# A change to a kernel

A Trainium2 kernel in raw Bass. Each change is traced through the code before it is run; then its result is given, and at the end why.

## The inputs

The reference program's inputs, by name, type and shape:

~~~text
L0_attn_x: float32 [8, 512, 256]
L0_attn_w_qkv: float32 [256, 768]
L0_attn_w_out: float32 [256, 256]
L0_attn_decay_param: float32 [16]
L0_ffn_router_w: float32 [32, 256]
L0_ffn_router_b: float32 [32]
L0_ffn_gate_w: float32 [32, 192, 256]
L0_ffn_up_w: float32 [32, 192, 256]
L0_ffn_down_w: float32 [32, 256, 192]
L0_ffn_shared_gate_w: float32 [192, 256]
L0_ffn_shared_up_w: float32 [192, 256]
L0_ffn_shared_down_w: float32 [256, 192]
~~~

## The kernel

This version passes the check below. Parts that the changes do not touch are left out, as marked.

~~~python
import concourse.bass as bass
from concourse import mybir
from contextlib import ExitStack
def moe_block(nc, x, w_qkv, w_out, decay_param, router_w, router_b, gate_w, up_w, down_w,
              shared_gate_w, shared_up_w, shared_down_w, w_late, out):
    f32, f16, i32, u32 = mybir.dt.float32, mybir.dt.float16, mybir.dt.int32, mybir.dt.uint32
    ALU = mybir.AluOpType
    ACT = mybir.ActivationFunctionType
    AX = mybir.AxisListType
    P = 128
    NB, S, H = x.shape
    T = NB * S
    NT = T // P
    TS = S // P
    HC = H // P
    HEADS = decay_param.shape[0]
    D = H // HEADS
    E, I, _ = gate_w.shape
    K = 4
# ... lines 20 to 22 left out
    GU = 2 * I
    GUW = HC * 2 * GU
    DNW = 4 * H
    EW = GUW + DNW
    NE = E + 1
    PREP = 3
    EARLY = PREP * NB
    ROUTED = T * K // P + E - 1
    TILES = NT + ROUTED
# ... lines 32 to 37 left out
    ROW = 2 * H + 32
    ID_AT, SHARE_AT, EXP_AT = 2 * H, 2 * H + 8, 2 * H + 16
# ... lines 40 to 42 left out
    with ctx:
# ... lines 44 to 47 left out
        def sem(name):
            return ctx.enter_context(nc.semaphore(name))
# ... lines 50 to 52 left out
        acc = [nc.dram_tensor(f"acc{n}_scratch", [T + P, H], f32, kind="Internal").ap() for n in range(ACCS)]
# ... lines 54 to 61 left out
        W = sb("W", [P, NE * EW], f16)
        LATE = (NE - EARLY) * EW // 2
        late = W[:, EARLY * EW:NE * EW].bitcast(f32)
        ARENA = 8448
        arena = sb("arena", [P, ARENA], f32)[:, :]
        def carver(region, size):
            at = [0]
            def carve(words):
                a = at[0]
                at[0] += words
                assert at[0] <= size, (at[0], size)
                return region[:, a:at[0]]
            return carve
        carve = carver(late, LATE)
        xnT = carve(HC * S).rearrange("p (c t) -> p c t", c=HC)
        wqkv_sb = carve(HC * 3 * H).rearrange("p (c n) -> p c n", c=HC)
        wout_sb = carve(HC * H).rearrange("p (c n) -> p c n", c=HC)
        kv = [carve(S) for _ in range(HC)]
        kphi = [carve(S) for _ in range(HC)]
        qks = [carve(S) for _ in range(HC)]
        qphi = [carve(S) for _ in range(HC)]
        ksum = [carve(S) for _ in range(HC)]
        kvsum = [carve(S) for _ in range(HC)]
        attn_words = carve(HC * S)
        attnT = attn_words.rearrange("p (c t) -> p c t", c=HC)
        rden_rows = attn_words.rearrange("p (j h) -> p j h", j=TS)
        xn = carve(TS * H).rearrange("p (j h) -> p j h", j=TS)
        blockones_at = carve(P)
        rden = carve(TS * HEADS)
        carve = carver(arena, ARENA)
        gu_nat = carve(PREP * 3 * H).rearrange("p (e m h) -> p e m h", e=PREP, m=3)
        dn_nat = carve(PREP * HC * (I + IC)).rearrange("p (e c i) -> p e c i", e=PREP, c=HC)
        row_words = carve(TS * H).rearrange("p (j h) -> p j h", j=TS)
        rows = row_words.bitcast(f16)
        x_sb = [carve(TS * H).rearrange("p (j h) -> p j h", j=TS) for _ in range(2)]
# ... lines 97 to 106 stand in the diff
        counts, tiles, tile_end = carve(E), carve(E), carve(E)
        at_end, step_up = carve(E), carve(E)
        ended = [carve(E) for _ in range(2)]
        half_word = carve(I)
        matched, share, token = carve(DEEP * K), carve(DEEP), carve(DEEP).bitcast(i32)
        STAGED = PREP * (3 * H + HC * (I + IC))
        carve = carver(arena[:, STAGED:], ARENA - STAGED)
        y_sb = [carve(H) for _ in range(ROUND)]
        xg_words = [carve(ROW // 2) for _ in range(XG)]
        xg = [words.bitcast(f16) for words in xg_words]
        xT = [carve(H).bitcast(f16).rearrange("p (s c t) -> p s c t", s=2, c=HC) for _ in range(2)]
        gate = carve(I)
        act32 = [carve(I) for _ in range(2)]
        halves = [words.bitcast(f16) for words in (half_word, carve(I))]
        aT = [carve(3 * P // 2).bitcast(f16).rearrange("p (n t) -> p n t", n=3) for _ in range(2)]
        sums = [[W[:, 2 * H * TS * (ACCS * b + n):2 * H * TS * (ACCS * b + n + 1)].bitcast(f32).rearrange("p (j h) -> p j h", j=TS)
# ... lines 123 to 136 left out
        before = sb("before", [P, P], f16)
# ... lines 138 to 144 left out
        picks = sb("picks", [P, TS * K * E], f16)
# ... lines 146 to 148 left out
        rank = sb("rank", [P, TS * K], f32)
        dest = sb("dest", [P, K * NT], i32)
# ... lines 151 to 153 left out
        payload = sb("payload", [P, TS * (ROW // 2 - H)], f32)[:, :].rearrange("p (j w) -> p j w", j=TS)
        ids = payload[:, :, 0:1].bitcast(i32)
        shares = payload[:, :, SHARE_AT // 2 - H:SHARE_AT // 2 - H + K]
        row_experts = payload[:, :, EXP_AT // 2 - H:EXP_AT // 2 - H + K]
# ... lines 158 to 175 left out
        psX = [psT[0][:, 0:H].bitcast(f16), psT[1][:, 0:H].bitcast(f16)]
# ... lines 177 to 179 left out
        psY = [psD[:, 0, 0:H], psD[:, 1, 0:H]]
# ... lines 181 to 217 left out
        top_done = sem("top_done")
        topi_done = sem("topi_done")
        prep_transposed = sem("prep_transposed")
        prep_hi = sem("prep_hi")
        prep_lo = sem("prep_lo")
        ids_made, route_made = sem("ids_made"), sem("route_made")
        share_shifted, share_exp, share_done = sem("share_shifted"), sem("share_exp"), sem("share_done")
        exps_done, picks_made, taken_done, seen_done = sem("exps_done"), sem("picks_made"), sem("taken_done"), sem("seen_done")
        rank_ready, picks_ranked, rank_done, dest_done = sem("rank_ready"), sem("picks_ranked"), sem("rank_done"), sem("dest_done")
        pay_stored = sem("pay_stored")
        list_loaded = [sem(f"list_loaded{n}") for n in range(LISTS)]
        rows_listed = [sem(f"rows_listed{n}") for n in range(LISTS)]
        dump_stored, zeros_made, zeros_stored = sem("dump_stored"), sem("zeros_made"), sem("zeros_stored")
# ... lines 231 to 237 stand in the diff
        y_stored = [sem(f"y_stored{c}") for c in range(ROUND)]
        x_turned, xT_done, share_picked, token_copied = sem("x_turned"), sem("xT_done"), sem("share_picked"), sem("token_copied")
        gu_ready, silu_done, a_done = sem("gu_ready"), sem("silu_done"), sem("a_done")
        a_hi_done, a_split = sem("a_hi_done"), sem("a_split")
        a_turned, aT_done = sem("a_turned"), sem("aT_done")
        y_ready, y_done = sem("y_ready"), sem("y_done")
        sums_loaded = [sem(f"sums_loaded{b}") for b in range(NB)]
        pairs_added, sums_added, out_stored = sem("pairs_added"), sem("sums_added"), sem("out_stored")
        block = ctx.enter_context(nc.Block())
        def shared_tile(t):
            return 0 <= t < NT
        def routed_tile(t):
            return NT <= t < TILES
        def a_tile(t):
# ... lines 252 to 260 stand in the diff
                return y_kept[t % ROUND], 16 * (t // ROUND + 1)
            return y_stored[t % ROUND], 16 * ((t - NT) // ROUND + 1)
        class Step:
            def __init__(self, b):
                self.b = b
                self.past, self.before, self.now, self.after = 2 <= b, 1 <= b <= NB, b < NB, b < NB - 1
        def steps(do):
            for b in range(NB + 1):
                do(Step(b))
        def wait_apart(eng, semaphore, value):
            eng.wait_ge(semaphore, value)
            nc.vector.memset(carrier[:, :], 0.0)
        SLOTS = [("prep", n) for n in range(6)] \
            + [("xn2", j) for j in range(TS)] + [("prep", n) for n in range(6, 9)]
        assert len(SLOTS) == 13
        ORDER = [("rank", 0)] + SLOTS
# ... lines 277 to 288 left out
        def wait_bank(eng, kind, n, st):
            at = ORDER.index((kind, n))
            for b in range(st.b, -1, -1):
                for other in reversed(ORDER[:at] if b == st.b else ORDER):
# ... lines 293 to 295 left out
        def load_experts(eng, b):
# ... lines 297 to 300 left out
                                 (shared_up_w[0:P - IC], gu_nat[IC:P, 0, 1]), (shared_up_w[P - IC:I], gu_nat[:, 0, 2]),
                                 (shared_down_w.rearrange("(c p) i -> p c i", p=P), dn_nat[:, 0, :, 0:I]),
                                 (shared_down_w[:, P:I].rearrange("(c p) i -> p c i", p=P), dn_nat[:, 0, :, I:I + IC])):
                    eng.dma_start(dst, src).then_inc(wstage_loaded, 16)
            e = PREP * b - 1 + q0
            which = slice(e, e + PREP - q0)
            for src, dst in ((gate_w[which, 0:P], gu_nat[:, q0:PREP, 0]), (gate_w[which, P:I], gu_nat[0:IC, q0:PREP, 1]),
                             (up_w[which, 0:P - IC], gu_nat[IC:P, q0:PREP, 1]), (up_w[which, P - IC:I], gu_nat[:, q0:PREP, 2])):
                eng.dma_start(dst, src.rearrange("e p h -> p e h")).then_inc(wstage_loaded, 16)
            for q in range(q0, PREP):
                down = down_w[e + q - q0]
                eng.dma_start(dn_nat[:, q, :, 0:I], down.rearrange("(c p) i -> p c i", p=P)).then_inc(wstage_loaded, 16)
                eng.dma_start(dn_nat[:, q, :, I:I + IC], down[:, P:I].rearrange("(c p) i -> p c i", p=P)).then_inc(wstage_loaded, 16)
# ... lines 314 to 321 stand in the diff
            row_at = [[sp.alloc_register(f"row_at{half}_{n}") for n in range(BATCH)] for half in range(2)]
            row_of = [0] * TILES
            def rows_of(batch):
# ... lines 325 to 334 stand in the diff
                    sp.wait_ge(x_turned, t - XG + 1)
                    if routed_tile(t - XG):
                        sp.wait_ge(share_picked, t - XG - NT + 1)
                if shared_tile(t):
                    sp.dma_start(xg_words[c][:, 0:H], xrow_tiles[t][:, 0:H]).then_inc(xg_loaded[c], 16)
                else:
                    if t == NT:
                        for j in range(NT - LISTS, NT):
                            sp.wait_ge(*listed(j))
                        sp.wait_ge(pads_listed, 16 * E)
                    if (t - NT) % BATCH == 0:
                        rows_of((t - NT) // BATCH)
                    sp.dma_start(xg_words[c], xlist[bass.ds(row_of[t], P)]).then_inc(xg_loaded[c], 16)
# ... lines 348 to 355 left out
            def store_payload(b):
                sp.wait_ge(ids_made, b + 1)
                sp.wait_ge(share_done, b + 1)
                sp.dma_start(xrow_v[b][:, :, H:ROW // 2], payload).then_inc(pay_stored, 16)
            FIRST = XG
            def load_list(j):
                if j >= LISTS:
                    sp.wait_ge(*listed(j - LISTS))
                if j == 0:
                    sp.wait_ge(pad_stored, 16)
                sp.wait_ge(xrow_stored, 16 * (j // TS + 1))
                sp.wait_ge(pay_stored, 16 * (j // TS + 1))
                sp.dma_start(list_row[j % LISTS][:, :], xrow_tiles[j]).then_inc(list_loaded[j % LISTS], 16)
# ... lines 369 to 380 stand in the diff
                    sp.wait_ge(x1_done, 2 * b)
                    sp.dma_start(x1_v[b - 1], x1_sb).then_inc(x1_stored, 16)
                    sp.wait_ge(split_done, 2 * b)
                    sp.dma_start(xrow_v[b - 1][:, :, 0:H], row_words).then_inc(xrow_stored, 16)
                if st.now:
                    if not st.before:
                        sp.wait_ge(setup_mm, 1)
                    sp.dma_start(x1_sb, xv[b]).then_inc(residual_loaded, 16)
                if b == 1:
                    sp.wait_ge(pads_made, 1)
                    sp.dma_start(pad_block, pad_row).then_inc(pad_stored, 16)
                    sp.wait_ge(pad_stored, 16)
# ... lines 393 to 404 stand in the diff
                if b == 0:
# ... lines 406 to 428 stand in the diff
                for n in range(ACCS):
                    sp.dma_start(sums[b][n], acc_v[n][b]).then_inc(sums_loaded[b], 16)
            for b in range(NB):
                sp.wait_ge(sums_added, b + 1)
                sp.dma_start(out_v[b], sums[b][0]).then_inc(out_stored, 16)
            sp.wait_ge(out_stored, 16 * NB)
        def w_halves(e, part):
# ... lines 436 to 448 stand in the diff
            nc.gpsimd.memset(row_words, 0.0).then_inc(zeros_made, 1)
            nc.gpsimd.memset(headsel, 0.0).then_inc(setup_pool, 1)
            nc.gpsimd.memset(ones_row, 1.0).then_inc(consts_made, 1)
            nc.gpsimd.memset(mhalf[:, :], -0.5).then_inc(consts_made, 1)
            nc.gpsimd.memset(eps[:, :], LN_EPS).then_inc(consts_made, 1)
            pool.wait_ge(setup_pool, 2)
            nc.gpsimd.affine_select(out=ident32[:, :], in_=ident32[:, :], compare_op=ALU.not_equal, fill=1.0,
                                    base=0, pattern=[[-1, P]], channel_multiplier=1).then_inc(consts_made, 1)
            hv = headsel.rearrange("p (h d) -> p h d", d=D)
            nc.gpsimd.affine_select(out=hv, in_=hv, compare_op=ALU.not_equal, fill=1.0,
                                    base=0, pattern=[[-1, HEADS], [0, D]], channel_multiplier=1).then_inc(consts_made, 1)
            pool.wait_ge(consts_made, 5)
            nc.gpsimd.tensor_copy(ident16[:, :], ident32[:, :]).then_inc(consts_made, 1)
# ... lines 462 to 473 left out
            nc.gpsimd.memset(pad_row, 0.0).then_inc(setup_pool, 1)
            pool.wait_ge(setup_pool, 6)
            nc.gpsimd.iota(pad_row[:, ID_AT // 2:ID_AT // 2 + 1].bitcast(i32), [[0, 1]], base=T, channel_multiplier=1).then_inc(pads_made, 1)
            def k_sum_product(b, c):
                pool.wait_ge(qphi_done, HC * b + c + 1)
                pool.wait_ge(ksum_done, HC * b + c + 1)
                nc.gpsimd.tensor_tensor(qks[c], qphi[c], ksum[c], ALU.mult).then_inc(qks_done, 1)
            def kv_sum_product(b, c):
                pool.wait_ge(kvsum_done, HC * b + c + 1)
                nc.gpsimd.tensor_tensor(kvsum[c], qphi[c], kvsum[c], ALU.mult).then_inc(qkv_done, 1)
            def root(n, b):
                pool.wait_ge(ln_aggr[n], TS * b + TS)
# ... lines 486 to 497 stand in the diff
                if b >= 1:
                    pool.wait_ge(pay_stored, 16 * b)
                nc.gpsimd.iota(ids, [[P, TS], [0, 1]], base=P * TS * b, channel_multiplier=1).then_inc(ids_made, 1)
# ... lines 501 to 537 stand in the diff
            for t in range(NT - ROUND, NT):
                pool.wait_ge(*y_sent(t))
            for t in range(NT, TILES):
                pool.wait_ge(token_copied, t - NT + 1)
                pool.wait_ge(y_done, t + 1)
                if t - ACCS >= NT:
                    pool.wait_ge(*y_sent(t - ACCS))
                nc.gpsimd.indirect_dma_start(acc[t % ACCS][:, :], bass.IndirectOffsetOnAxis(ap=token[:, (t - NT) % DEEP:(t - NT) % DEEP + 1], axis=0),
                                             y_sb[t % ROUND], None, compute_op=ALU.add).then_inc(y_stored[t % ROUND], 16)
        @block.scalar
        def _(act):
            act.dma_start(decay_in[:, :], decay_param.rearrange("(h o) -> h o", o=1)).then_inc(consts_loaded, 16)
            act.dma_start(rb_row, router_b.rearrange("(o e) -> o e", o=1)).then_inc(consts_loaded, 16)
# ... lines 551 to 553 left out
            nc.scalar.activation(decay[:, :], psT[0][:, 0:HC], ACT.Exp, scale=-1.0).then_inc(setup_act, 1)
            nc.scalar.activation(blockones, psT[1][:, 0:P], ACT.Copy).then_inc(setup_act, 1)
            nc.scalar.activation(rb[:, :], psV[:, 0:E], ACT.Copy).then_inc(setup_act, 1)
            nc.scalar.activation(rwT[:, :, 0, :], psD[:, 0, 0:HC * E].rearrange("p (c e) -> p c e", c=HC), ACT.Copy).then_inc(setup_act, 1)
            def act_tile(t):
                if t == 0:
                    share_out(NB - 1)
                if a_tile(t):
# ... lines 562 to 564 left out
                    nc.scalar.activation(gate, psG[t % 2][:, 0:I], ACT.Silu, scale=1 / WS).then_inc(silu_done, 1)
                if a_tile(t - 1):
                    u = (t - 1) % 2
                    act.wait_ge(a_turned, t)
                    nc.scalar.activation(aT[u].rearrange("p n t -> p (n t)"), psA[u], ACT.Copy).then_inc(aT_done, 1)
                if a_tile(t):
                    act.wait_ge(a_done, t + 1)
                    nc.scalar.activation(halves[t % 2][:, 0:I], act32[t % 2], ACT.Copy).then_inc(a_hi_done, 1)
                if a_tile(t - 2):
                    if t == 2:
                        act.wait_ge(xrow_stored, 16 * NB)
                    act.wait_ge(y_ready, t - 1)
                    if t - 2 >= ROUND:
                        act.wait_ge(*y_sent(t - 2 - ROUND))
                    if routed_tile(t - 2):
                        act.wait_ge(share_picked, t - 2 - NT + 1)
# ... lines 581 to 596 stand in the diff
            def xn_out(b):
                for c in range(HC):
                    act.wait_ge(xn_transposed, HC * b + c + 1)
                    nc.scalar.activation(xnT[:, c, :], psN[c][:, :], ACT.Copy).then_inc(xnT_ready, 1)
            def rows_hi(b, h):
                act.wait_ge(xn2_ready, TS * b + 2 * h + 2)
                nc.scalar.activation(rows[:, 2 * h:2 * h + 2, 0:H], xn2[:, 2 * h:2 * h + 2], ACT.Copy).then_inc(hi_done, 1)
            def prep_out(b, n):
                act.wait_ge(prep_transposed, 9 * b + n + 1)
                dst, _, width = w_halves(PREP * b + n // 3, n % 3)
                nc.scalar.activation(dst, bank_of("prep", n)[:, 0:width], ACT.Copy, scale=WS).then_inc(prep_hi, 1)
            def k_parts(b, c):
                act.wait_ge(k_ready, HC * b + c + 1)
                nc.scalar.activation(kv[c], psK[:, :], ACT.Exp)
                nc.scalar.activation(kphi[c], psK[:, :], ACT.Relu).then_inc(k_acted, 1)
            def q_parts(b, c):
                act.wait_ge(q_ready, HC * b + c + 1)
                nc.scalar.activation(qks[c], psQ[:, :], ACT.Exp)
                nc.scalar.activation(qphi[c], psQ[:, :], ACT.Relu).then_inc(q_acted, 1)
            def step(st):
                b = st.b
                if st.now:
                    k_parts(b, 0)
                if st.before:
                    act.wait_ge(den_inverted, b)
                    nc.scalar.activation(attn_words.rearrange("p (n d) -> p n d", d=D), rden[:, :].unsqueeze(2).to_broadcast([P, TS * HEADS, D]), ACT.Copy).then_inc(rden_spread, 1)
                if st.now:
# ... lines 624 to 629 stand in the diff
                    prep_out(b, 0)
                    q_parts(b, 1)
                    prep_out(b, 1)
                    prep_out(b, 2)
                if b + 2 < NB:
                    act.wait_ge(xn_ready, TS * (b + 1))
                    act.dma_start(x_sb[b % 2], xv[b + 2]).then_inc(x_loaded[b % 2], 16)
                if st.before:
                    if b == 1:
                        act.wait_ge(zeros_stored, 16 * (NB + 1))
                    else:
                        act.wait_ge(xrow_stored, 16 * (b - 1))
                    rows_hi(b - 1, 0)
# ... lines 643 to 651 left out
                if st.before:
                    for j in range(TS):
                        act.wait_ge(xn2_transposed, TS * (b - 1) + j + 1)
                        nc.scalar.activation(xT2[j % 2].rearrange("p s c t -> p (s c t)"),
                                             bank_of("xn2", j)[:, 0:H].bitcast(f16), ACT.Copy).then_inc(xT2_ready, 1)
# ... lines 657 to 664 left out
        def _(dve):
# ... lines 666 to 674 left out
            for j in range(TS):
                nc.vector.tensor_scalar(xn[:, j], x_sb[0][:, j], mv[0][:, j, 0:1], rstd[0][:, j:j + 1],
                                        ALU.subtract, ALU.mult).then_inc(xn_ready, 1)
            dve.wait_ge(setup_act, 4)
            nc.vector.tensor_scalar(decay[:, :], decay[:, :], 1.0, None, ALU.add).then_inc(setup_dve, 1)
            nc.vector.tensor_tensor(rwT[:, :, 1, :], psD[:, 0, 0:HC * E].rearrange("p (c e) -> p c e", c=HC),
                                    rwT[:, :, 0, :], ALU.subtract).then_inc(setup_dve, 1)
# ... lines 682 to 685 left out
            def norm(n, dst, src, b, done):
                dve.wait_ge(ln_rstd[n], b + 1)
                for j in range(TS):
                    nc.vector.tensor_scalar(dst[:, j], src[:, j], mv[n][:, j, 0:1], rstd[n][:, j:j + 1],
                                            ALU.subtract, ALU.mult).then_inc(done, 1)
            def phi(b, c):
# ... lines 692 to 697 left out
                nc.vector.tensor_tensor_scan(ksum[c], decay[:, c:c + 1].to_broadcast([P, S]), kphi[c], 0.0, ALU.mult, ALU.add).then_inc(ksum_done, 1)
            def k_times_v(b, c):
# ... lines 700 to 702 left out
                nc.vector.tensor_tensor(kv[c], psV[:, :], kphi[c], ALU.mult).then_inc(kv_done, 1)
            def kv_sum(b, c):
                dve.wait_ge(kv_done, HC * b + c + 1)
                nc.vector.tensor_tensor_scan(kvsum[c], decay[:, c:c + 1].to_broadcast([P, S]), kv[c], 0.0, ALU.mult, ALU.add).then_inc(kvsum_done, 1)
            def prep_out(b, n):
                dve.wait_ge(prep_hi, 9 * b + n + 1)
                hi, dst, width = w_halves(PREP * b + n // 3, n % 3)
                nc.vector.scalar_tensor_tensor(dst, bank_of("prep", n)[:, 0:width], WS, hi, ALU.mult, ALU.subtract).then_inc(prep_lo, 1)
            def step(st):
# ... lines 712 to 723 left out
                if st.before:
                    for c in range(HC):
# ... lines 726 to 728 left out
                        nc.vector.tensor_tensor(attnT[:, c, :], kvsum[c], psD[:, c, :], ALU.mult).then_inc(attn_done, 1)
# ... lines 730 to 734 left out
                if st.before:
                    for h in range(2):
# ... lines 737 to 739 left out
                        nc.vector.tensor_tensor(x1_sb[:, 2 * h:2 * h + 2], psD[:, h, :].rearrange("p (j h) -> p j h", h=H),
# ... lines 741 to 747 left out
                    dve.wait_ge(xn_transposed, HC * b + HC)
                    norm(0, xn, x_sb[(b + 1) % 2], b + 1, xn_ready)
                if st.now:
                    kv_sum(b, 0)
                if st.now:
                    for n in range(3):
                        prep_out(b, n)
                if st.before:
                    dve.wait_ge(x1_stored, 16 * b)
                    norm(1, xn2, x1_sb, b - 1, xn2_ready)
                if st.now:
                    for n in range(3, 6):
                        prep_out(b, n)
# ... lines 761 to 766 stand in the diff
                                            rb[:, :].unsqueeze(1).to_broadcast([P, TS, E]), ALU.add).then_inc(logits_done, 1)
                if st.now:
                    for n in range(6, 9):
                        prep_out(b, n)
                if st.before:
                    wait_apart(dve, logits_done, b + 1)
                    for j in range(TS):
                        nc.vector.max(top8[:, j], logits[:, j]).then_inc(top_done, 1)
                    wait_apart(dve, top_done, TS * b)
                    for j in range(TS):
                        nc.vector.max_index(idx8[:, j], top8[:, j], logits[:, j]).then_inc(topi_done, 1)
            links = [0]
            def link(instruction):
# ... lines 780 to 782 left out
            def choose(b):
# ... lines 784 to 786 left out
                v.tensor_tensor(shares, top8[:, :, 0:K], top8[:, :, 0:1].to_broadcast([P, TS, K]), ALU.subtract).then_inc(share_shifted, 1)
                dve.wait_ge(topi_done, TS * (b + 1))
                v.tensor_copy(row_experts, idx8[:, :, 0:K]).then_inc(exps_done, 1)
            def count_rows(b):
                v = nc.vector
                dve.wait_ge(exps_done, b + 1)
                v.tensor_tensor(picks_v, iota_e[:, :].unsqueeze(1).unsqueeze(1).to_broadcast([P, TS, K, E]),
                                row_experts.unsqueeze(3).to_broadcast([P, TS, K, E]), ALU.is_equal).then_inc(picks_made, 1)
# ... lines 795 to 800 left out
            picks_v = picks[:, :].rearrange("p (j k e) -> p j k e", j=TS, k=K)
            ranked = picks[:, :].bitcast(mybir.dt.int16)
            ranked_v = ranked.rearrange("p (j k e) -> p j k e", j=TS, k=K)
            def rank_picks(b):
                v = nc.vector
                dve.wait_ge(rank_ready, b + 1)
                v.tensor_tensor(ranked_v, picks_v, bank_of("rank", 0)[:, 0:TS * E].rearrange("p (j e) -> p j e", j=TS).unsqueeze(2).to_broadcast([P, TS, K, E]),
                                ALU.mult).then_inc(picks_ranked, 1)
                dve.wait_ge(picks_ranked, b + 1)
                v.tensor_reduce(rank[:, :], ranked.rearrange("p (n e) -> p n e", e=E), AX.X, ALU.add).then_inc(rank_done, 1)
            def place(b):
                v = nc.vector
                dve.wait_ge(rank_done, b + 1)
                v.scalar_tensor_tensor(dest[:, TS * K * b:TS * K * (b + 1)].rearrange("p (j k) -> p j k", k=K), row_experts, float(CAP), rank[:, :].rearrange("p (j k) -> p j k", k=K),
                                       ALU.mult, ALU.add).then_inc(dest_done, 1)
# ... lines 816 to 818 left out
                v.scalar_tensor_tensor(shares, shares, SCALE / WS, share_sum[:, :].unsqueeze(2).to_broadcast([P, TS, K]),
                                       ALU.mult, ALU.mult).then_inc(share_done, 1)
# ... lines 821 to 827 left out
            def end_tiles():
                v = nc.vector
                v.scalar_tensor_tensor(at_end[:, :], iota_e[:, :], float(CAP), counts[:, :], ALU.mult, ALU.add)
                link(v.tensor_copy(tiles[:, :], tiles_i[:, :]))
                link(v.tensor_tensor_scan(tile_end[:, :], one[:, :].to_broadcast([P, E]), tiles[:, :], 0.0, ALU.mult, ALU.add))
                link(v.scalar_tensor_tensor(at_end[:, :], tile_end[:, :], -float(P), at_end[:, :], ALU.mult, ALU.add))
                link(v.tensor_tensor(step_up[:, 0:E - 1], at_end[:, 1:E], at_end[:, 0:E - 1], ALU.subtract))
            def own_tiles(n):
                v = nc.vector
                link(v.tensor_scalar(ended[n][:, :], tile_end[:, :], row[:, n:n + 1], None, ALU.is_le, ALU.add, accum_out=owner[:, n:n + 1]))
                link(v.tensor_tensor(ended[n][:, 0:E - 1], ended[n][:, 0:E - 1], step_up[:, 0:E - 1], ALU.mult))
                link(v.tensor_reduce(first[:, n:n + 1], ended[n][:, 0:E - 1], AX.X, ALU.add))
            def place_tiles():
                v = nc.vector
                link(v.scalar_tensor_tensor(first[:, :], row[:, :], float(P), first[:, :], ALU.mult, ALU.add))
                link(v.tensor_scalar(first[:, :], first[:, :], at_end[:, 0:1], None, ALU.add))
                v.scalar_tensor_tensor(first_row[:, :], owner[:, :], float(E), first[:, :], ALU.is_lt, ALU.mult).then_inc(owner_done, 1)
            def tables_out():
# ... lines 846 to 848 left out
                v.tensor_scalar(owner_i[:, :], owner_all[0:1, :], float(E - 1), float(EW), ALU.min, ALU.mult).then_inc(tables_done, 1)
# ... lines 850 to 853 left out
            def share_pick(t):
                if routed_tile(t):
                    if t - NT >= DEEP:
                        dve.wait_ge(y_done, t - DEEP + 1)
                        dve.wait_ge(*y_sent(t - DEEP))
                    n = (t - NT) % DEEP
                    came = xg[t % XG]
                    nc.vector.tensor_copy(token[:, n:n + 1], came[:, ID_AT:ID_AT + 2].bitcast(i32)).then_inc(token_copied, 1)
                    nc.vector.scalar_tensor_tensor(matched[:, n * K:(n + 1) * K], came[:, EXP_AT:EXP_AT + 2 * K].bitcast(f32), owner_all[:, t - NT:t - NT + 1],
                                                   came[:, SHARE_AT:SHARE_AT + 2 * K].bitcast(f32), ALU.is_equal, ALU.mult,
                                                   accum_out=share[:, n:n + 1]).then_inc(share_picked, 1)
            def dve_tile(t):
# ... lines 866 to 873 left out
                if a_tile(t):
                    dve.wait_ge(silu_done, t + 1)
                    nc.vector.scalar_tensor_tensor(act32[t % 2], psG[t % 2][:, I:GU], 1 / WS, gate, ALU.mult, ALU.mult).then_inc(a_done, 1)
                if a_tile(t + 1):
                    share_pick(t + 1)
                if a_tile(t):
                    dve.wait_ge(a_hi_done, t + 1)
                    both = halves[t % 2]
                    nc.vector.tensor_tensor(both[:, I:2 * P], act32[t % 2][:, P:I], both[:, P:I], ALU.subtract).then_inc(a_split, 1)
                    nc.vector.tensor_tensor(both[:, 2 * P:3 * P], act32[t % 2][:, 0:P], both[:, 0:P], ALU.subtract).then_inc(a_split, 1)
                if t == 0:
                    rank_picks(NB - 1)
                    place(NB - 1)
                if t == 1:
                    count_tiles()
                if t == 2:
                    end_tiles()
                if t in (3, 4):
# ... lines 892 to 904 stand in the diff
                dve_tile(t)
            for b in range(NB):
                dve.wait_ge(sums_loaded[b], 16 * ACCS)
                nc.vector.tensor_tensor(sums[b][0], sums[b][0], sums[b][1], ALU.add).then_inc(pairs_added, 1)
                dve.wait_ge(pairs_added, b + 1)
                nc.vector.tensor_tensor(sums[b][0], sums[b][0], sums[b][2], ALU.add).then_inc(sums_added, 1)
        @block.tensor
        def _(pe):
            pe.wait_ge(consts_made, 6)
            pe.wait_ge(consts_loaded, 48)
            for c in range(HC):
                nc.tensor.matmul(psT[0][:, c:c + 1], headsel[:, c * P:(c + 1) * P], decay_in[:, :], start=True, stop=True)
            nc.tensor.matmul(psT[1][:, 0:P], headsel[:, 0:P], headsel[:, 0:P], start=True, stop=True)
# ... lines 918 to 929 left out
            def prep_in(st, n):
# ... lines 931 to 937 left out
                else:
                    for c in range(HC):
                        nc.tensor.transpose(bank[:, c * P:(c + 1) * P], dn_nat[:, q, c, 0:P], ident32[:, :])
                        last = nc.tensor.transpose(bank[:, H + c * P:H + (c + 1) * P],
                                                   dn_nat[:, q, c, P:I + IC], ident32[:, :])
                last.then_inc(prep_transposed, 1)
# ... lines 944 to 969 left out
                    last = nc.tensor.transpose(psX[t % 2][:, n * P:(n + 1) * P], xg[t % XG][:, n * P:(n + 1) * P], ident16[:, :])
                last.then_inc(x_turned, 1)
            expert_at = [[pe.alloc_register(f"expert_at{half}_{n}") for n in range(BATCH)] for half in range(2)]
            at_of = [0] * TILES
            def experts_of(batch):
                pe.load(expert_at[batch % 2], owner_i[0:1, BATCH * batch:BATCH * (batch + 1)])
                for n, r in enumerate(expert_at[batch % 2][0:ROUTED - BATCH * batch]):
                    at_of[NT + BATCH * batch + n] = pe.snap(r, min_val=0, max_val=(E - 1) * EW)
            def weights(t, off, width, height=P):
                if shared_tile(t):
                    return W[0:height, off:off + width]
                return W[0:height, bass.ds(at_of[t] + (EW + off), width)]
            def pe_tile(t):
# ... lines 983 to 989 stand in the diff
                    for sx, sw in ((0, 0), (0, 1), (1, 0)):
                        for h in range(HC):
                            last = nc.tensor.matmul(psG[t % 2][:, 0:GU], xT[t % 2][:, sx, h], weights(t, (2 * h + sw) * GU, GU),
                                                    start=(n == 0), stop=(n == 3 * HC - 1))
                            n += 1
                    last.then_inc(gu_ready, 1)
                if t + 4 >= NT and (t + 4 - NT) % BATCH == 0 and t + 4 < TILES:
                    experts_of((t + 4 - NT) // BATCH)
                if routed_tile(t):
                    for q in range(4):
                        pe.lower_ap(weights(t, GUW + q * H, H))
                if a_tile(t + 1):
# ... lines 1002 to 1019 left out
                if a_tile(t - 2):
# ... lines 1021 to 1023 left out
                    for n, (part, q, height) in enumerate(parts):
                        last = nc.tensor.matmul(psY[u], aT[u][0:height, part], weights(t - 2, GUW + q * H, H, height), start=(n == 0), stop=(n == len(parts) - 1))
                    last.then_inc(y_ready, 1)
                if routed_tile(t + 1):
                    for part in range(2 * HC):
                        pe.lower_ap(weights(t + 1, part * GU, GU))
            def hold_clock(n, bank=psV[:, :]):
                for _ in range(n):
                    nc.tensor.matmul(bank, ident16[:, :], W[:, 0:S], start=True, stop=True)
            def project(dst, st, c, which, acted, ready):
# ... lines 1034 to 1036 left out
                for h in range(HC):
                    last = nc.tensor.matmul(dst[:, :], wqkv_sb[:, h, which * H + c * P:which * H + (c + 1) * P], xnT[:, h, :],
                                            start=(h == 0), stop=(h == HC - 1))
                last.then_inc(ready, 1)
            def step(st):
# ... lines 1042 to 1067 left out
                if st.before:
                    pe.wait_ge(attn_done, HC * b)
                    for j in range(TS):
                        for c in range(HC):
                            last = nc.tensor.matmul(psD[:, j // 2, (j % 2) * H:(j % 2 + 1) * H], attnT[:, c, j * P:(j + 1) * P],
# ... lines 1073 to 1092 left out
                if st.before:
                    for j in range(TS):
# ... lines 1095 to 1097 left out
                        bank = bank_of("xn2", j)[:, 0:H].bitcast(f16)
                        for s in range(2):
                            for c in range(HC):
                                last = nc.tensor.transpose(bank[:, (s * HC + c) * P:(s * HC + c + 1) * P],
                                                           rows[:, j, s * H + c * P:s * H + (c + 1) * P], ident16[:, :])
# ... lines 1103 to 1144 left out
def kernel(**inputs):
# ... lines 1146 to 1150 left out
    given['w_late'] = laid_out(*[given[f'L0_ffn_{n}_w'][23:] for n in ('gate', 'up', 'down')])
    nc = _bacc.Bacc("TRN2", target_bir_lowering=False, num_devices=1)
    arrays, args = {}, []
    for name in _INS + ['w_late']:
# ... lines 1155 to 1164 left out
~~~

## The check

Each version is built for the chip and then run in the instruction-level simulator with its race detector on. The run must end, and the outputs must be finite and agree with the reference within bounds. A version can fail by a data race, a semaphore race, a deadlock, NaN or inf, wrong values, a read of memory that it has not written, or a refusal by the build. The simulator fills memory that was never written with NaN and refuses most reads of bytes that still belong to an earlier tile.

## Change 1, to the kernel above

~~~diff
--- before.py
+++ after.py
@@ -97,10 +97,11 @@
         x1_sb = carve(TS * H).rearrange("p (j h) -> p j h", j=TS)
         xn2 = x1_sb
         xT2 = [carve(H).bitcast(f16).rearrange("p (s c t) -> p s c t", s=2, c=HC) for _ in range(2)]
-        LW = GUW // 2 + DNW // 2
         carve = carver(arena, ARENA)
         STAGES = 2
-        stage = [carve(LW) for _ in range(STAGES)]
+        PART_AT = [0, GU, 2 * GU, 2 * GU + 2 * H]
+        PARTS = len(PART_AT) - 1
+        stage = [[carve(PART_AT[p + 1] - PART_AT[p]) for p in range(PARTS)] for _ in range(STAGES)]
         owner_all = carve(LISTED)
         owner_i = carve(LISTED)[0:1].bitcast(i32)
         row_i = carve(LISTED)[0:1].bitcast(i32)
@@ -231,7 +232,7 @@
         chain = sem("chain")
         counts_ready, counts_kept, pads_made, pad_stored, pads_listed = sem("counts_ready"), sem("counts_kept"), sem("pads_made"), sem("pad_stored"), sem("pads_listed")
         owner_done, owner_turned, tables_done = sem("owner_done"), sem("owner_turned"), sem("tables_done")
-        late_loaded = [sem(f"late_loaded{n}") for n in range(STAGES)]
+        late_loaded = [[sem(f"late_loaded{n}_{p}") for p in range(PARTS)] for n in range(STAGES)]
         late_hi, late_lo = sem("late_hi"), sem("late_lo")
         xg_loaded = [sem(f"xg_loaded{c}") for c in range(XG)]
         y_kept = [sem(f"y_kept{c}") for c in range(ROUND)]
@@ -252,9 +253,8 @@
             return 0 <= t < TILES
         def listed(j):
             return rows_listed[j % LISTS], 16 * K * (j // LISTS + 1)
-        def tiles_listed(b):
-            return range(3 * (b - 3), 3 * (b - 2)) if 3 <= b < NB else range(3 * (NB - 3), 3 * (NB - 3) + 5) if b == NB else range(0)
-        IN_WINDOW = tiles_listed(NB)[-1] + 1
+        LIST_FROM = [0, 0, 0] + [4 + 13 * n for n in range(NB - 2)] + [89]
+        FETCHED = [(LIST_FROM[b] + 7) // K for b in range(NB + 2)]
         PADDED = [E * max(b - 1, 0) // (NB - 2) for b in range(NB + 1)]
         def y_sent(t):
             if shared_tile(t):
@@ -314,8 +314,10 @@
         def staged(b):
             return 16 * (4 + 2 * PREP) * (b + 1) + 16 * 4
         LATE_N = NE - EARLY
-        def late_tile(t):
-            return (t - 5) // 3 if 5 <= t < 5 + 3 * LATE_N and (t - 5) % 3 == 0 else None
+        IN_LAST_PASS = STAGES * PARTS
+        def late_part(t):
+            k = t - 2 - (t - 2) // 4
+            return divmod(IN_LAST_PASS + k, PARTS) if 2 <= t and t % 4 != 1 and IN_LAST_PASS + k < PARTS * LATE_N else None
         WS = 256.0
         @block.sync
         def _(sp):
@@ -325,10 +327,10 @@
                 sp.load(row_at[batch % 2], row_i[0:1, BATCH * batch:BATCH * (batch + 1)])
                 for n, r in enumerate(row_at[batch % 2][0:ROUTED - BATCH * batch]):
                     row_of[NT + BATCH * batch + n] = sp.snap(r, min_val=0, max_val=E * CAP - P)
-            def load_late(n):
+            def load_late(n, p):
                 if n >= STAGES:
-                    sp.wait_ge(late_lo, n - STAGES + 1)
-                sp.dma_start(stage[n % STAGES], w_late[n]).then_inc(late_loaded[n % STAGES], 16)
+                    sp.wait_ge(late_lo, PARTS * (n - STAGES) + p + 1)
+                sp.dma_start(stage[n % STAGES][p], w_late[n][:, PART_AT[p]:PART_AT[p + 1]]).then_inc(late_loaded[n % STAGES][p], 16)
             def load_tile(t):
                 c = t % XG
                 if t >= XG:
@@ -369,12 +371,15 @@
             def step(st):
                 b = st.b
                 if b >= 3:
-                    for j in tiles_listed(b)[1:3]:
-                        load_list(j)
+                    load_list(FETCHED[b])
                 if b == NB:
                     sp.wait_ge(xn_ready, TS * NB)
                     for t in range(FIRST):
                         load_tile(t)
+                    sp.wait_ge(prep_transposed, 9 * NB)
+                    for n in range(STAGES):
+                        for p in range(PARTS):
+                            load_late(n, p)
                 if st.past:
                     store_payload(b - 2)
                 if st.before:
@@ -393,12 +398,9 @@
                 if 1 <= b < NB - 1:
                     for e in range(PADDED[b], PADDED[b + 1]):
                         sp.dma_start(xlist_e[e, 0:P], pad_block).then_inc(pads_listed, 16)
-                if b == 2:
-                    load_list(0)
-                if b >= 3:
-                    for j in tiles_listed(b)[3:]:
+                if b >= 2:
+                    for j in range(FETCHED[b] + 1 if b >= 3 else 0, FETCHED[b + 1]):
                         load_list(j)
-                    load_list(tiles_listed(b)[-1] + 1)
                 if st.after:
                     sp.wait_ge(prep_transposed, 9 * b + 9)
                     load_experts(sp, b + 1)
@@ -406,23 +408,23 @@
                     for n in range(2):
                         sp.dma_start(acc[n][T:T + P], x[0, 0:P]).then_inc(dump_stored, 16)
             steps(step)
-            sp.wait_ge(prep_transposed, 9 * NB)
             AHEAD = XG - 1
             for t in range(TILES + ROUND):
                 if AHEAD <= t + AHEAD < TILES and t + AHEAD >= FIRST:
                     load_tile(t + AHEAD)
                 if t < STAGES:
-                    load_late(t)
+                    for p in range(PARTS):
+                        load_late(STAGES + t, p)
                 if t == 9:
                     store_payload(NB - 1)
-                if t % 2 == 0 and IN_WINDOW + 1 + t // 2 < NT:
-                    load_list(IN_WINDOW + 1 + t // 2)
+                if t % 2 == 0 and FETCHED[NB + 1] + t // 2 < NT:
+                    load_list(FETCHED[NB + 1] + t // 2)
                 if shared_tile(t - 3):
                     sp.wait_ge(y_done, t - 2)
                     sp.dma_start(acc1_tiles[t - 3], y_sb[(t - 3) % ROUND]).then_inc(y_kept[(t - 3) % ROUND], 16)
-                n = late_tile(t - 1)
-                if n is not None and n + STAGES < LATE_N:
-                    load_late(n + STAGES)
+                if late_part(t - 2) and late_part(t - 2)[0] + STAGES < LATE_N:
+                    n, p = late_part(t - 2)
+                    load_late(n + STAGES, p)
             for c in range(ROUND):
                 sp.wait_ge(*y_sent(TILES - ROUND + c))
             for b in range(NB):
@@ -436,13 +438,6 @@
             off = 2 * part * GU if part < HC else GUW
             width = GU if part < HC else 2 * H
             return W[:, e * EW + off:e * EW + off + width], W[:, e * EW + off + width:e * EW + off + 2 * width], width
-        def late_gu(n):
-            at = (EARLY + n) * EW
-            both = W[:, at:at + GUW].rearrange("p (h s n) -> p h s n", h=HC, s=2)
-            return both[:, :, 0], both[:, :, 1]
-        def late_dn(n):
-            at = (EARLY + n) * EW + GUW
-            return W[:, at:at + DNW // 2], W[:, at + DNW // 2:at + DNW]
         @block.gpsimd
         def _(pool):
             nc.gpsimd.memset(ident32[:, :], 0.0).then_inc(setup_pool, 1)
@@ -486,12 +481,12 @@
                 nc.gpsimd.tensor_tensor(vare[n][:, :], mv[n][:, :, 1], eps[:, :], ALU.add).then_inc(ln_vare[n], 1)
                 pool.wait_ge(ln_vare[n], b + 1)
                 nc.gpsimd.tensor_tensor(rstd[n][:, :], vare[n][:, :], mhalf[:, :], ALU.pow).then_inc(ln_rstd[n], 1)
-            def list_rows(j, which=range(K)):
-                for k in which:
-                    if k == 0:
+            def list_rows(a, z):
+                for n in range(a, z):
+                    j = n // K
+                    if n % K == 0:
                         pool.wait_ge(list_loaded[j % LISTS], 16 * (j // LISTS + 1))
                         pool.wait_ge(dest_done, j // TS + 1)
-                    n = K * j + k
                     nc.gpsimd.indirect_dma_start(xlist[:, :], bass.IndirectOffsetOnAxis(ap=dest[:, n:n + 1], axis=0),
                                                  list_row[j % LISTS][:, :], None).then_inc(rows_listed[j % LISTS], 16)
             def number_rows(b):
@@ -501,37 +496,41 @@
             def step(st):
                 b = st.b
                 def list_some(a, z):
-                    for n in range(a, min(z, K * len(tiles_listed(b)))):
-                        list_rows(tiles_listed(b)[n // K], [n % K])
+                    if b >= 2:
+                        list_rows(min(LIST_FROM[b] + a, LIST_FROM[b + 1]), min(LIST_FROM[b] + z, LIST_FROM[b + 1]))
                 if st.past:
                     number_rows(b - 2)
-                list_some(0, 3)
+                if b >= 3:
+                    list_some(0, 3)
                 if st.after:
                     root(0, b + 1)
-                list_some(3, 6)
+                if b >= 3:
+                    list_some(3, 6)
                 if st.now:
                     k_sum_product(b, 0)
-                list_some(6, 8)
+                if b >= 3:
+                    list_some(6, 8)
                 if st.before:
                     root(1, b - 1)
                 if st.now:
                     kv_sum_product(b, 0)
-                list_some(8, 9)
+                if b >= 3:
+                    list_some(8, 9)
                 if st.before:
                     for h in range(2):
                         part = slice(2 * h, 2 * h + 2)
                         pool.wait_ge(hi_done, 2 * (b - 1) + h + 1)
                         nc.gpsimd.tensor_tensor(rows[:, part, H:2 * H], xn2[:, part], rows[:, part, 0:H], ALU.subtract).then_inc(split_done, 1)
-                list_some(9, 12)
+                if b >= 3:
+                    list_some(9, 12)
                 if st.now:
                     k_sum_product(b, 1)
                     kv_sum_product(b, 1)
-                list_some(12, 20)
+                list_some(12 if b >= 3 else 0, 20)
             root(0, 0)
             steps(step)
             number_rows(NB - 1)
-            for j in range(IN_WINDOW, NT):
-                list_rows(j)
+            list_rows(LIST_FROM[NB + 1], K * NT)
             pool.wait_ge(x1_stored, 16 * NB)
             pool.wait_ge(dump_stored, 16 * 2)
             pool.wait_ge(zeros_stored, 16 * (NB + 1))
@@ -581,16 +580,15 @@
                         nc.scalar.activation(y_sb[(t - 2) % ROUND], psY[t % 2], ACT.Copy, scale=share[:, (t - 2 - NT) % DEEP:(t - 2 - NT) % DEEP + 1]).then_inc(y_done, 1)
                     else:
                         nc.scalar.activation(y_sb[(t - 2) % ROUND], psY[t % 2], ACT.Copy, scale=1 / WS).then_inc(y_done, 1)
-                n = late_tile(t)
-                if n is not None:
-                    act.wait_ge(late_loaded[n % STAGES], 16 * (n // STAGES + 1))
-                    if n == 0:
+                if late_part(t):
+                    if t == 2:
                         act.wait_ge(proj_ready, 2 * NB)
                         act.wait_ge(attn_done, HC * NB)
-                    hi, _ = late_gu(n)
-                    nc.scalar.activation(hi, stage[n % STAGES][:, 0:GUW // 2].rearrange("p (h n) -> p h n", h=HC), ACT.Copy, scale=WS).then_inc(late_hi, 1)
-                    hi, _ = late_dn(n)
-                    nc.scalar.activation(hi, stage[n % STAGES][:, GUW // 2:LW], ACT.Copy, scale=WS).then_inc(late_hi, 1)
+                    late_high(*late_part(t))
+            def late_high(n, p):
+                act.wait_ge(late_loaded[n % STAGES][p], 16 * (n // STAGES + 1))
+                hi, _, _ = w_halves(EARLY + n, p)
+                nc.scalar.activation(hi, stage[n % STAGES][p], ACT.Copy, scale=WS).then_inc(late_hi, 1)
             def share_out(b):
                 act.wait_ge(share_shifted, b + 1)
                 nc.scalar.activation(shares, shares, ACT.Exp).then_inc(share_exp, 1)
@@ -624,6 +622,10 @@
                     q_parts(b, 0)
                 if st.past:
                     share_out(b - 2)
+                if b == NB:
+                    for n in range(STAGES):
+                        for p in range(PARTS):
+                            late_high(n, p)
                 if st.now:
                     k_parts(b, 1)
                 if st.now:
@@ -761,6 +763,10 @@
                     phi(b, 1)
                     k_times_v(b, 1)
                     kv_sum(b, 1)
+                if b == NB:
+                    for n in range(STAGES):
+                        for p in range(PARTS):
+                            late_low(n, p)
                 if st.before:
                     dve.wait_ge(logits_ready, TS * b)
                     nc.vector.tensor_tensor(logits[:, :, :], psD[:, 0, 0:TS * E].rearrange("p (j e) -> p j e", e=E),
@@ -892,13 +898,12 @@
                     own_tiles(t - 3)
                 if t == 5:
                     place_tiles()
-                n = late_tile(t)
-                if n is not None:
-                    dve.wait_ge(late_hi, 2 * n + 2)
-                    hi, lo = late_gu(n)
-                    nc.vector.scalar_tensor_tensor(lo, stage[n % STAGES][:, 0:GUW // 2].rearrange("p (h n) -> p h n", h=HC), WS, hi, ALU.mult, ALU.subtract)
-                    hi, lo = late_dn(n)
-                    nc.vector.scalar_tensor_tensor(lo, stage[n % STAGES][:, GUW // 2:LW], WS, hi, ALU.mult, ALU.subtract).then_inc(late_lo, 1)
+                if late_part(t - 1):
+                    late_low(*late_part(t - 1))
+            def late_low(n, p):
+                dve.wait_ge(late_hi, PARTS * n + p + 1)
+                hi, lo, _ = w_halves(EARLY + n, p)
+                nc.vector.scalar_tensor_tensor(lo, stage[n % STAGES][p], WS, hi, ALU.mult, ALU.subtract).then_inc(late_lo, 1)
             dve.wait_ge(route_made, 7)
             steps(step)
             for t in range(TILES + 1):
@@ -983,7 +988,7 @@
                 if t == 0:
                     turn_in(0)
                 if t == NT:
-                    pe.wait_ge(late_lo, LATE_N)
+                    pe.wait_ge(late_lo, PARTS * LATE_N)
                 if a_tile(t):
                     pe.wait_ge(xT_done, t + 1)
                     n = 0
~~~

### Trace

1. The hunks in order.
 - Carve: `stage` becomes 2 lists of PARTS pieces at `PART_AT`.
 - Semaphores: `late_loaded` becomes 2 x PARTS.
 - Helpers: `tiles_listed` and `IN_WINDOW` give way to `LIST_FROM` and `FETCHED`.
 - `late_tile` gives way to `late_part`, with `IN_LAST_PASS`.
 - `load_late(n, p)` waits on `late_lo` per part.
 - The SP step loads lists by `FETCHED` and issues the first late loads at b == NB.
 - The SP tile loop has new indices for lists and late loads.
 - `late_gu` and `late_dn` go, with `w_halves` in their place.
 - The pool's `list_rows(a, z)` and `list_some` work in scatter numbers.
 - ScalarE and VectorE get `late_high` and `late_low`, in the last pass and in tiles.
 - TensorE waits for `PARTS * LATE_N`.

2. Sizes. Slices `2*h:2*h+2` for h in 0..1 give TS = 4. `psD[:, j // 2, (j % 2) * H:...]` in a bank of 512 words fits H = 256, so HC = 2. `both[:, 2P:3P]` in 2I fp16 fits I = 192. Then GU = 384, GUW = 1536, DNW = 1024, EW = 2560. `[23:]` for the late experts gives EARLY = 24, hence NB = 8 and NT = 32. `LIST_FROM` agrees: 4 + 13*5 = 69 at index 8, then 89 at index 9. E = 32 fits the old schedule of 9 late experts, ending at tile 29, so LATE_N = 9.

3. Stage carve. `PART_AT = [0, 384, 768, 1280]`, PARTS = 3, 2 x 1280 = 2560 words, the same total as 2*LW. No following name moves.

4. Do parts land in the same places of W? Part 0 is `W[e*EW+0 : +384]` for hi and the next 384 for lo; part 1 starts at 768; part 2 starts at 1536 with 512 and 512. The old rearrangement "(h s n)" with h = 2, s = 2 names the same columns, and DNW // 2 = 512. The stage slices 0:384, 384:768, 768:1280 match the old source slices. Placement closes.

5. `late_part` by hand. t = 2: k = 0, 6 -> (2,0). t = 3 -> (2,1), t = 4 -> (2,2), t = 5 is skipped, t = 6: k = 3 -> (3,0). t = 18: k = 12 -> (6,0). t = 28: k = 26 - 6 = 20, 26 -> (8,2). t = 30: k = 21, 27 is not below 27, so None. That is 21 parts, plus 6 in the last pass: 27 = PARTS * LATE_N increments of `late_lo`. A tuple such as (2,0) is not empty and so is true. VectorE does part (8,2) at t = 29, ahead of TensorE's wait at t = 32. The counts close.

6. Loads. Experts 0 and 1 load at b = 8, experts 2 and 3 at t = 0 and 1, and experts 4 to 8 follow parts of n = 2 to 6. SP at t = 4 loads (4,0) after `late_lo >= 7`, which VectorE gives in tile 3. For n = 2, p = 0 the wait is 1, given in VectorE's last pass. Each semaphore has one DMA in flight, because the next load into a piece waits for the low half, which itself came after the load was consumed.

7. Does the last pass overwrite live bytes? Experts 0 and 1 cover late words 0..2559: `xnT` 0..1023 and `wqkv_sb` 1024..2559. Their last readers are TensorE's projections of b = 7. `late_high` waits for a load issued after `sp.wait_ge(prep_transposed, 9 * NB)`, and prep slot 8 of b = 7 follows those projections in the consumers' printed order; the PE step lines are left out. The Trainium skill's TensorE page states that matmuls complete in program order, so the last transpose's increment covers earlier projections. The same wait covers `gu_nat` and `dn_nat` under `stage`. `wout_sb` starts at 2560, expert 2, which keeps the `proj_ready` and `attn_done` waits at t == 2. No race is found here.

8. Pool listing. b = 2: scatters 0..3; b = 3: 4..16; b = 7: 56..68; b = 8: 69..88 through slots 3, 6, 8, 9, 12, 20. The tail runs 89..127. Each number occurs once, so the scatter order is complete.

9. SP list loads. `FETCHED` = [1, 1, 1, 2, 6, 9, 12, 15, 19, 24]. b = 2 loads j = 0, 1; b = 3 loads 2, then 3..5; b = 7 loads 15, then 16..18; b = 8 loads 19, then 20..23. For j = 5 at b = 3, `pay_stored` must reach 32, and `store_payload(1)` precedes it in that step. For j = 8 at b = 4, 48 is reached by `store_payload(2)` there. For j = 23 at b = 8, 96 is already issued. Inside the steps all is well.

10. Is the tail of the list loads still behind its payload? The loop has `if t == 9: store_payload(NB - 1)` and then `if t % 2 == 0 and FETCHED[NB + 1] + t // 2 < NT: load_list(...)`. With FETCHED[9] = 24: t = 0 loads 24, t = 2 loads 25, t = 4 loads 26, t = 6 loads 27 (batch 6, needing 112, issued at b = 8). t = 8 loads 28. `load_list(28)` has `sp.wait_ge(pay_stored, 16 * (j // TS + 1))` = 16 * 8 = 128. The payload stores issued so far are b - 2 for b = 2..8, numbers 0..6, so `pay_stored` is at most 112. The eighth is issued by the same SP stream at t = 9, behind the wait.

11. Could another engine supply it? The only increment of `pay_stored` printed is in `store_payload`, called in SP's step and at t == 9. Before the change the loop loaded `IN_WINDOW + 1 + t // 2` = 21 + t // 2, which reached 28 at t = 14, after t = 9. The new start of 24 moves that load to t = 8, one trip too early.

12. What follows: SP waits for its own later instruction. No tile rows load beyond those already fetched, the last list rows never come, and the output stores are never issued. This holds on every schedule.

13. Weighing. The late-weight overlay and the counts close. The wait at SP's t = 8 asks for 128 where 112 is all that can arrive, a certain self-wait. A hang is the forecast; a race in the last-pass overwrite is only a remote alternative.

Verdict before the run: it deadlocks (chance of passing: 3 in 100).

### Result

The version deadlocked.

~~~text
DeadlockException: Deadlock detected!
simulate(): machine quiescent with 29 timeline(s) still parked — deadlock:
  core 0 I-158: parked on SemWait { wait: SyncWait { sync_type: semaphore, id: 146, ant_name: Some("split_done"), wait_mode: sem_ge_imm, wait_value: Some(6), wait_reg: None }, receive_overhead_ns: 0 }
  core 0 I-2200: parked on SemWait { wait: SyncWait { sync_type: semaphore, id: 173, ant_name: Some("list_loaded3"), wait_mode: sem_ge_imm, wait_value: Some(16), wait_reg: None }, receive_overhead_ns: 8 }
  core 0 I-3871: parked on SemWait { wait: SyncWait { sync_type: semaphore, id: 147, ant_name: Some("xn2_transposed"), wait_mode: sem_ge_imm, wait_value: Some(9), wait_reg: None }, receive_overhead_ns: 8 }
[cut]
~~~

## Trying a fix

At b = 3 SP waits for `split_done` >= 6, which the pool gives in that pass after `list_some(8, 9)`. That slot holds scatter LIST_FROM[3] + 8 = 12, so j = 3, and parks on `list_loaded3` >= 16. SP loads 3 only behind its split wait, because `FETCHED[3]` = (4 + 7) // 4 = 2. Neither can move. The added `FETCHED` line set this off; b = 7 repeats it (scatter 64, list 16, fetched 15). The list holding offset 8 must load first, so the constant must be 8; this keeps the pool's slots as the change placed them. Step 10's wait is a second fault that this one stopped SP from reaching: `load_list(28)` needs the payload stored at t == 9, so that store must move to t == 8, where it precedes the load.

~~~diff
--- before.py
+++ after.py
@@ -255,5 +255,5 @@
             return rows_listed[j % LISTS], 16 * K * (j // LISTS + 1)
         LIST_FROM = [0, 0, 0] + [4 + 13 * n for n in range(NB - 2)] + [89]
-        FETCHED = [(LIST_FROM[b] + 7) // K for b in range(NB + 2)]
+        FETCHED = [(LIST_FROM[b] + 8) // K for b in range(NB + 2)]
         PADDED = [E * max(b - 1, 0) // (NB - 2) for b in range(NB + 1)]
         def y_sent(t):
@@ -416,5 +416,5 @@
                     for p in range(PARTS):
                         load_late(STAGES + t, p)
-                if t == 9:
+                if t == 8:
                     store_payload(NB - 1)
                 if t % 2 == 0 and FETCHED[NB + 1] + t // 2 < NT:
~~~

The front loads of b = 3 to 8 become 3, 6, 9, 12, 16, 19, each covering its pass's offset 8; `FETCHED[9]` stays 24. List 16 at b = 7 needs `pay_stored` 80, issued at b = 6, and list 28 now follows the eighth payload store. That store needs `share_done` 8, likely given in VectorE's tile 0. The remaining risk is a race in the last-pass overwrite or in a left-out wait, previously hidden by the deadlock. Chance of passing: 80 in 100.

The patched version passed the check.

The pass confirms both hunks together, in the simulator and not on a chip. It fits the cycle at b = 3; no run tested the t == 8 hunk alone. The patch cures the fault and keeps the change, giving up one trip of slack before SP waits for `share_done`. Twice "must" is too strong: "the constant must be 8", since 9 also covers offset 8, and "must move to t == 8", since later list loads would do. The source of `share_done` was guessed from partly left-out lines.

## Why change 1 failed

The code's own order of waits decides: everything that Pool consumes before it raises a count has to be loaded before SP stops for that count. The Trainium skill's page on debugging hangs names unsatisfiable semaphore waits as a cause, so a chip would hang too.

Before the change, `tiles_listed(b)[1:3]` put a pass's second and third tiles ahead of SP's wait, the first having been loaded earlier. Offset 8 fell in the third.

The second fault follows a simpler rule: an in-order queue cannot supply its own earlier wait from a later instruction.

The trace in hindsight. The outcome was right by another cause. Steps 10 to 12 recount a real self-wait, but the failing run stopped at b = 3, before it. The patched version removes it by storing the payload at t == 8, ahead of the list load; no run showed that fault alone.

Step 9 is false: "Inside the steps all is well." It tested `pay_stored` but not `split_done`. Step 8 listed slot 9 and did not set it against SP's order.

Step 7 rested partly on left-out TensorE lines. The failing run does not settle it; the patched version ran past the overwrite and its check reported no race.

To carry over. When a change moves which loads precede a wait on one queue, compute for every pass the highest item the other engine consumes before it raises that wait, and compare it with the highest item loaded by then.
